# A change to a kernel

A Trainium2 kernel in raw Bass. Each change is traced through the code before it is run; then its result is given, and at the end why.

## The inputs

From the reference program:

~~~python
kernel_name = 'mk_cond_seq_d4_seqx_r8_5e3d57'
~~~

The reference program's inputs, by name, type and shape:

~~~text
x: float32 [32, 32, 128]
itok_B_0_15: int32 [32]
itok_B_0_7: int32 [32]
itok_B_0_2: int32 [32]
condB_theta: float32 [32]
condB_phi: float32 [32]
L0_cond_down_W: float32 [32, 128]
L0_cond_down_b: float32 [32]
L0_cond_up_W: float32 [128, 32]
L0_cond_up_b: float32 [128]
L0_cond_expert_W: float32 [16, 32, 32]
L0_cond_expert_b: float32 [16, 32]
L0_cond_domain_emb: float32 [16, 32]
L0_cond_ln_gamma: float32 [128]
L0_cond_ln_beta: float32 [128]
L1_cond_Wi: float32 [8, 128, 512]
L1_cond_bi: float32 [8, 512]
L1_cond_Wo: float32 [8, 512, 128]
L1_cond_bo: float32 [8, 128]
L1_cond_gamma: float32 [8, 128]
L1_cond_beta: float32 [8, 128]
L2_cond_w1_nr: float32 [128, 128]
L2_cond_b1_nr: float32 [128]
L2_cond_w2_nr: float32 [128, 128]
L2_cond_b2_nr: float32 [128]
L2_cond_w1_tsr: float32 [128, 128]
L2_cond_b1_tsr: float32 [128]
L2_cond_w2_tsr: float32 [128, 128]
L2_cond_b2_tsr: float32 [128]
L2_cond_w1_sr: float32 [128, 256]
L2_cond_b1_sr: float32 [256]
L2_cond_w2_sr: float32 [256, 128]
L2_cond_b2_sr: float32 [128]
L2_cond_w3_sr: float32 [128, 128]
L2_cond_b3_sr: float32 [128]
L2_cond_gamma: float32 [128]
L2_cond_beta: float32 [128]
~~~

## The kernel

This version passes the check below. Parts that the changes do not touch are left out, as marked.

~~~python
import concourse.bass as bass
from concourse import mybir
from contextlib import ExitStack
fp32 = mybir.dt.float32
i32 = mybir.dt.int32
ACT = mybir.ActivationFunctionType
ALU = mybir.AluOpType
AX = mybir.AxisListType
ENG = mybir.EngineType
P = 128
B, S, D = 32, 32, 128
NT = B * S // P
BT = P // S
HALF = NT // 2
HC = HALF * P
HB = B // 2
A, E0 = 32, 16
E1, I1 = 8, 512
NC1 = I1 // P
NW = (B + (BT - 1) * E1) // BT
PAD = B * S
WARM_UP = 9
NXS = 3
WROW = 8
HALF_PI = 1.5707963267948966
EPS0, EPS1, EPS2 = 1e-5, 1e-12, 1e-5
R_BI, R_BO, R_G1, R_BE1, R_G0, R_BE0, R_NR, R_TSR, R_SR, R_SR2, R_LAST = 0, 32, 40, 48, 56, 57, 58, 59, 60, 62, 63
NR = 66
L2_BANK = {(0, 0): 2, (0, 1): 3, (0, 2): 4, (0, 3): 5, (1, 0): 6, (1, 1): 7, (0, 4): 0,
           (1, 2): 1, (1, 3): 2, (1, 4): 4}
LAST_BANK = (3, 5, 6, 7)
L2_ORDER = [(0, 0), (0, 1), (0, 2), (0, 3), (1, 0), (1, 1), (0, 4), (1, 2), (1, 3), (1, 4)]
def conditional_layers(nc, x, idx_domain, idx_expert, idx_cond, theta, phi,
                       down_W, down_b, up_W, up_b, expert_W, expert_b, domain_emb, g0, be0,
                       Wi, bi, Wo, bo, g1, be1,
# ... lines 36 to 38 left out
    with ctx:
        def sb(name, shape, dt=fp32):
            return ctx.enter_context(nc.sbuf_tensor(name, shape, dt))
        def sem(name):
            return ctx.enter_context(nc.semaphore(name))
        x_tok = sb("x_tok", [P, NT, D])
        xT = sb("xT", [P, NT * P])
        x1T = sb("x1T", [P, PAD + BT * S])
        x2T = sb("x2T", [P, PAD + BT * S])
        x2rT = sb("x2rT", [P, NT * P])
        ident = sb("ident", [P, P])
        vec_rows = sb("vec_rows", [NR, P])
        vecT = sb("vecT", [P, NR])
        down_rows = sb("down_rows", [A, D])
        downT = sb("downT", [P, A])
        down_col = sb("down_col", [A, 1])
        up_rows = sb("up_rows", [P, A])
        upT = sb("upT", [A + 1, D])
        hid = sb("hid", [A, NT * P])
        hid2 = sb("hid2", [A + 1, NT * P])
# ... lines 59 to 72 left out
        before = sb("before", [B, B])
        ones = sb("ones", [B, B])
# ... lines 75 to 94 left out
        win_p = sb("win_p", [B, WROW], i32)
        win = sb("win", [1, NW * WROW], i32)
        bat_i = sb("bat_i", [P, B], i32)
        bat = sb("bat", [P, 3, B])
        quad = sb("quad", [P, BT])
        ang_q = sb("ang_q", [P, 2 * NT, BT])
        ang_t = sb("ang_t", [P, 2, NT])
        ang = sb("ang", [P, 8, NT])
        trig = sb("trig", [P, 8, NT])
        last_b = sb("last_b", [P, B])
        c_last = sb("c_last", [P, 2, B])
        mhalf = sb("mhalf", [P, HALF])
        stats = sb("stats", [P, 2, HALF, 6])
        mv = sb("mv", [P, 2, HALF, 2])
        vpe = sb("vpe", [P, 2, HALF])
        rstd = sb("rstd", [P, 2, HALF])
        r_sb = sb("r_sb", [P, NT, D])
        z0 = sb("z0", [P, NT, D])
        wi_st = sb("wi_st", [P, 3, I1])
        wo = sb("wo", [P, E1, NC1, D])
        hT = sb("hT", [P, 2, I1])
        xs = sb("xs", [P, NXS, P])
        xrT = sb("xrT", [P, 2, P])
        z1 = sb("z1", [P, 2, D])
        st1 = sb("st1", [P, 2, 6])
        mv1 = sb("mv1", [P, 2, 2])
        vpe1 = sb("vpe1", [P, 2, 1])
        rstd1 = sb("rstd1", [P, 2, 1])
        w1 = sb("w1", [P, 4, P])
        w2s = sb("w2s", [P, 2, P])
        w_last = sb("w_last", [P, 3, P])
        h2 = sb("h2", [P, 2, 4, HC])
        h3 = sb("h3", [P, 2, HC])
        g2r = sb("g2r", [P, D])
        be2r = sb("be2r", [P, D])
# ... lines 130 to 134 left out
        bank = [ctx.enter_context(nc.psum_tensor(f"bank{i}", [P, 512], fp32)) for i in range(8)]
        ld_dom, ld_exp, ld_bat, ld_cond = sem("ld_dom"), sem("ld_exp"), sem("ld_bat"), sem("ld_cond")
        ld_x = [sem(f"ld_x{i}") for i in range(2)]
        ld_vec, ld_du, ld_dcol, ld_upb = sem("ld_vec"), sem("ld_du"), sem("ld_dcol"), sem("ld_upb")
        ld_wg, ld_eb = sem("ld_wg"), sem("ld_eb")
        ld_wo, ld_l2, ld_rows = sem("ld_wo"), sem("ld_l2"), sem("ld_rows")
        ld_wi = [sem(f"ld_wi{i}") for i in range(3)]
        ld_win = sem("ld_win")
        stored = sem("stored")
        ident_ready, consts = sem("ident_ready"), sem("consts")
        idx_ready, before_ready, rank_psum, win_ready = (
            sem("idx_ready"), sem("before_ready"), sem("rank_psum"), sem("win_ready"))
        angles_ready, trig_ready = sem("angles_ready"), sem("trig_ready")
        small_psum, small_ready = sem("small_psum"), sem("small_ready")
# ... lines 149 to 151 left out
        o0_psum, mv_ready, rstd_ready = sem("o0_psum"), sem("mv_ready"), sem("rstd_ready")
        z0_ready, z0T_psum, x1_ready = sem("z0_ready"), sem("z0T_psum"), sem("x1_ready")
        xs_ready, up_done, gelu_done, xr_ready, down_done = (
            sem("xs_ready"), sem("up_done"), sem("gelu_done"), sem("xr_ready"), sem("down_done"))
        mv1_ready, rstd1_ready, z1_ready, z1T_done, x2_done = (
            sem("mv1_ready"), sem("rstd1_ready"), sem("z1_ready"), sem("z1T_done"), sem("x2_done"))
# ... lines 158 to 163 left out
        block = ctx.enter_context(nc.Block())
        def row(v):
            return v.rearrange("(a b) -> a b", a=1)
        def col(v):
            return v.rearrange("(a b) -> a b", b=1)
        def everywhere(v, parts):
            return row(v).to_broadcast([parts, v.shape[0]])
        def tiles(b):
            return bank[b].rearrange("p (k c) -> p k c", c=P)
        def win_values(engine, w, first, n, top):
            return nc.values_load_multi_w_load_instructions(
                win[0:1, w * WROW + first:w * WROW + first + n], engines=[engine], min_val=0, max_val=top,
                skip_runtime_bounds_check_because="computed on chip as sums of one-hot picks, within the range")[1]
        def window_columns(engine, w):
            return win_values(engine, w, 0, BT, PAD + (BT - 1) * S)
        def window_expert(engine, w):
            return win_values(engine, w, BT, 1, E1 - 1)[0]
        def fours(v, t):
            return v.rearrange("p t (q f) -> p t q f", f=4)[:, t, :, :]
        def trig4(k, t):
            return trig[:, None, k:k + 4, t].to_broadcast([P, D // 4, 4])
        def pairs(v, t):
            return v.rearrange("p t (q a f) -> p t q a f", a=2, f=2)[:, t, :, :, :]
        def trig2(f, t):
            return trig[:, None, 4 + f:8:2, t].to_broadcast([P, D // 4, 2])
        x_view = x.rearrange("(t r) s d -> (r s) t d", r=BT)
        out_view = out.rearrange("(t r) s d -> (r s) t d", r=BT)
        @block.sync
        def _(sp):
            sp.dma_start(dom_i[:, :], col(idx_domain)).then_inc(ld_dom, 16)
            sp.dma_start(exp_i[:, :], everywhere(idx_expert, B)).then_inc(ld_exp, 16)
            sp.dma_start(expcol_i[:, :], col(idx_expert)).then_inc(ld_exp, 16)
            for h in range(2):
                sp.dma_start(x_tok[:, h * HALF:(h + 1) * HALF, :],
                             x_view[:, h * HALF:(h + 1) * HALF, :]).then_inc(ld_x[h], 16)
            sp.dma_start(bat_i[:, :], everywhere(idx_cond, P)).then_inc(ld_cond, 16)
            for i, v in enumerate((theta, phi)):
                sp.dma_start(bat[:, 1 + i, :], everywhere(v, P)).then_inc(ld_bat, 16)
            sp.wait_ge(win_ready, 1)
            sp.dma_start(win.rearrange("a (w n) -> a w n", n=WROW), win_p[0:NW, :]).then_inc(ld_win, 16)
            sp.wait_ge(ld_win, 16)
            def load_wi(w):
                e = window_expert(ENG.SP, w)
                if w >= 3:
                    sp.wait_ge(up_done, w - 2)
                sp.dma_start(wi_st[:, w % 3, :],
                             Wi.rearrange("e h i -> (e h) i")[bass.ds(e * P, P), :]).then_inc(ld_wi[w % 3], 16)
            load_wi(0)
            for h in range(2):
                es = slice(h * E1 // 2, (h + 1) * E1 // 2)
                sp.dma_start(wo[:, es, :, :], Wo[es].rearrange("e (c i) h -> i e c h", i=P)).then_inc(ld_wo, 16)
            for w in range(1, NW):
                load_wi(w)
            for h in range(2):
                sp.wait_ge(y_ready, HALF * (h + 1))
                sp.dma_start(out_view[:, h * HALF:(h + 1) * HALF, :],
                             y[:, h * HALF:(h + 1) * HALF, :]).then_inc(stored, 16)
            sp.wait_ge(stored, 32)
        @block.tensor
        def _(pe):
            T = nc.tensor
            pe.wait_ge(ident_ready, 1)
            for _ in range(WARM_UP):
                T.matmul(bank[5][:, 0:P], ident[:, :], ident[:, :], start=True, stop=True)
            pe.wait_ge(before_ready, 1)
            T.matmul(bank[7][0:B, 0:B], ones[:, :], before[:, :], start=True, stop=True).then_inc(rank_psum, 1)
            for h in range(2):
                pe.wait_ge(ld_x[h], 16)
                for k in range(HALF):
                    last = T.transpose(bank[h][:, k * P:(k + 1) * P], x_tok[:, h * HALF + k, :], ident[:, :])
                last.then_inc(xT_psum, 1)
            pe.wait_ge(ld_du, 32)
            T.transpose(bank[6][:, 0:A], down_rows[:, :], ident[0:A, 0:A])
            T.transpose(bank[6][0:A, P:2 * P], up_rows[:, :], ident[:, :]).then_inc(small_psum, 1)
            pe.wait_ge(small_ready, 1)
            for h in range(2):
                pe.wait_ge(xT_ready, h + 1)
                T.matmul(bank[2 + h][0:A, :], downT[:, :], xT[:, h * HC:(h + 1) * HC],
                         start=True, stop=True).then_inc(hid_psum, 1)
            pe.wait_ge(ld_vec, 16 * 13)
            T.transpose(bank[6][:, 2 * P:2 * P + NR], vec_rows[:, :],
                        ident[0:NR, 0:NR]).then_inc(small_psum, 1)
            pe.wait_ge(wgT_ready, 1)
            for h in range(2):
                pe.wait_ge(hid_ready, h + 1)
                for k in range(HB):
                    b = h * HB + k
                    last = T.matmul(bank[4 + h][0:A, k * S:(k + 1) * S], wgT[:, :, b], hid[:, b * S:(b + 1) * S],
                                    start=True, stop=True)
                last.then_inc(hid2_psum, 1)
            for h in range(2):
                pe.wait_ge(hid2_ready, h + 1)
                for k in range(HALF):
                    t = h * HALF + k
                    last = T.matmul(bank[h][:, k * P:(k + 1) * P], hid2[:, t * P:(t + 1) * P], upT[:, :],
                                    start=True, stop=True)
                last.then_inc(o0_psum, 1)
            for h in range(2):
                pe.wait_ge(z0_ready, h + 1)
                for k in range(HALF):
                    last = T.transpose(bank[2 + h][:, k * P:(k + 1) * P], z0[:, h * HALF + k, :], ident[:, :])
                last.then_inc(z0T_psum, 1)
            def up(w):
                pe.wait_ge(ld_wi[w % 3], 16 * (w // 3 + 1))
                pe.wait_ge(xs_ready, w + 1)
                if w >= 2:
                    pe.wait_ge(gelu_done, w - 1)
                for c in range(NC1):
                    last = T.matmul(bank[4 + w % 2][:, c * P:(c + 1) * P], wi_st[:, w % 3, c * P:(c + 1) * P],
                                    xs[:, w % NXS, :], start=True, stop=True)
                last.then_inc(up_done, 1)
            def down(w, e):
                pe.wait_ge(xr_ready, w + 1)
                if w >= 2:
                    pe.wait_ge(z1_ready, w - 1)
                o = bank[6 + w % 2][:, 0:D]
                T.matmul(o, xrT[:, w % 2, :], ident[:, :], start=True, stop=False)
                pe.wait_ge(gelu_done, w + 1)
                for c in range(NC1):
                    last = T.matmul(o, hT[:, w % 2, c * P:(c + 1) * P], wo[:, bass.ds(e, 1), c, :],
                                    start=False, stop=(c == NC1 - 1))
                last.then_inc(down_done, 1)
            def backT(w):
                pe.wait_ge(z1_ready, w + 1)
                if w >= 2:
                    pe.wait_ge(x2_done, w - 1)
                T.transpose(bank[w % 2][:, 0:P], z1[:, w % 2, :], ident[:, :]).then_inc(z1T_done, 1)
            pe.wait_ge(ld_win, 16)
            for w in range(NW + 2):
                if w < NW:
                    e_next = window_expert(ENG.PE, w)
                    up(w)
                if 1 <= w <= NW:
                    if w == 1:
                        pe.wait_ge(ld_wo, 32)
                    down(w - 1, e_now)
                e_now = e_next
                if w >= 2:
                    backT(w - 2)
            pe.wait_ge(x2_done, NW)
            pe.wait_ge(ld_l2, 16 * 7)
            def first_layer(h, k):
                T.matmul(bank[L2_BANK[h, k]][:, :], w1[:, k, :], x2T[:, h * HC:(h + 1) * HC],
                         start=True, stop=True).then_inc(l2_psum, 1)
            def second_layer(h):
                b = bank[L2_BANK[h, 4]][:, :]
                T.matmul(b, w2s[:, 0, :], h2[:, h, 2, :], start=True, stop=False)
                T.matmul(b, w2s[:, 1, :], h2[:, h, 3, :], start=False, stop=True).then_inc(l2_psum, 1)
# ... lines 312 to 335 left out
        def _(act):
            V = nc.scalar
            act.dma_start(down_rows[:, :], down_W).then_inc(ld_du, 16)
            act.dma_start(up_rows[:, :], up_W).then_inc(ld_du, 16)
            act.dma_start(down_col[:, :], col(down_b)).then_inc(ld_dcol, 16)
            act.dma_start(upT[A:A + 1, :], row(up_b)).then_inc(ld_upb, 16)
            for r0, v in ((R_G0, row(g0)), (R_BE0, row(be0)),
                          (R_BI, bi.rearrange("e (c i) -> (e c) i", i=P)), (R_BO, bo), (R_G1, g1), (R_BE1, be1),
                          (R_NR, row(b1_nr)), (R_TSR, row(b1_tsr)),
                          (R_SR, b1_sr.rearrange("(a b) -> a b", b=P)), (R_SR2, row(b2_sr)),
                          (R_LAST, row(b2_nr)), (R_LAST + 1, row(b2_tsr)), (R_LAST + 2, row(b3_sr))):
                act.dma_start(vec_rows[r0:r0 + v.shape[0], :], v).then_inc(ld_vec, 16)
            for h in range(2):
                act.wait_ge(xT_psum, h + 1)
                V.copy(xT[:, h * HC:(h + 1) * HC], bank[h][:, :]).then_inc(xT_ready, 1)
            act.wait_ge(small_psum, 1)
            V.copy(downT[:, :], bank[6][:, 0:A])
            V.copy(upT[0:A, :], bank[6][0:A, P:2 * P]).then_inc(small_ready, 1)
            act.wait_ge(ld_dcol, 16)
            for h in range(2):
                act.wait_ge(hid_psum, h + 1)
                V.activation(hid[:, h * HC:(h + 1) * HC], bank[2 + h][0:A, :], ACT.Gelu,
                             bias=down_col[:, 0:1]).then_inc(hid_ready, 1)
            act.wait_ge(small_psum, 2)
            V.copy(vecT[:, :], bank[6][:, 2 * P:2 * P + NR]).then_inc(small_ready, 1)
            act.wait_ge(angles_ready, 1)
            V.activation(trig[:, :, :], ang[:, :, :], ACT.Sin).then_inc(trig_ready, 1)
            for k, v in ((0, w1_nr), (1, w1_tsr)):
                act.dma_start(w1[:, k, :], v).then_inc(ld_l2, 16)
            act.dma_start(w1[:, 2:4, :], w1_sr.rearrange("h (c k) -> h c k", k=P)).then_inc(ld_l2, 16)
            act.dma_start(w2s[:, :, :], w2_sr.rearrange("(c h) k -> h c k", h=P)).then_inc(ld_l2, 16)
            for k, v in enumerate((w2_nr, w2_tsr, w3_sr)):
                act.dma_start(w_last[:, k, :], v).then_inc(ld_l2, 16)
            for dst, v in ((g2r, g2), (be2r, be2)):
                act.dma_start(dst[:, :], everywhere(v, P)).then_inc(ld_rows, 16)
            act.wait_ge(small_ready, 2)
            act.wait_ge(z0T_psum, 1)
            V.activation(x1T[:, 0:HC], bank[2][:, :], ACT.Identity, bias=vecT[:, R_BE0:R_BE0 + 1],
                         scale=vecT[:, R_G0:R_G0 + 1]).then_inc(x1_ready, 1)
            act.wait_ge(ld_win, 16)
            for w in range(NW + 2):
                if w < NW:
                    e = window_expert(ENG.Activation, w)
                    act.wait_ge(up_done, w + 1)
                    if w >= 2:
                        act.wait_ge(down_done, w - 1)
                    for c in range(NC1):
                        last = V.activation(hT[:, w % 2, c * P:(c + 1) * P],
                                            bank[4 + w % 2][:, c * P:(c + 1) * P],
                                            ACT.Gelu, bias=vecT[:, bass.ds(e * NC1 + (R_BI + c), 1)])
                    last.then_inc(gelu_done, 1)
                if w >= 2 and w % 2:
                    v = w - 2
                    e = window_expert(ENG.Activation, v)
                    cols = window_columns(ENG.Activation, v)
                    act.wait_ge(z1T_done, v + 1)
                    act.wait_ge(x2_done, v)
                    for j, c in enumerate(cols):
                        last = V.activation(x2T[:, bass.ds(c, S)], bank[v % 2][:, j * S:(j + 1) * S], ACT.Identity,
                                            bias=vecT[:, bass.ds(e + R_BE1, 1)], scale=vecT[:, bass.ds(e + R_G1, 1)])
                    last.then_inc(x2_done, 1)
            for n, (h, k) in enumerate(L2_ORDER):
                act.wait_ge(l2_psum, n + 1)
                dst = h3[:, h, :] if k == 4 else h2[:, h, k, :]
                r = (R_NR, R_TSR, R_SR, R_SR + 1, R_SR2)[k]
                V.activation(dst, bank[L2_BANK[h, k]][:, :], ACT.Gelu, bias=vecT[:, r:r + 1]).then_inc(l2_gelu, 1)
        @block.vector
        def _(dve):
            V = nc.vector
            steps = [0]
            def then(ins):
                steps[0] += 1
                ins.then_inc(dstep, 1)
                dve.wait_ge(dstep, steps[0])
# ... lines 410 to 424 left out
            then(V.scalar_tensor_tensor(keycol[:, 1:2], keycol[:, 0:1], float(B), iota_p[:, :], ALU.mult, ALU.add))
            V.tensor_scalar(before[:, :], keys[:, :], keycol[:, 1:2], None, ALU.is_gt).then_inc(before_ready, 1)
            then(V.tensor_tensor(c_lt[:, :, :], exp_f[:, None, :].to_broadcast([B, E1 + 1, B]),
                                 iota_r[:, 0:E1 + 1, None].to_broadcast([B, E1 + 1, B]), ALU.is_lt))
            then(V.tensor_reduce(s_cum[:, :], c_lt[:, :, :], AX.X, ALU.add))
            then(V.tensor_tensor(n_e[:, :], s_cum[:, 1:E1 + 1], s_cum[:, 0:E1], ALU.subtract))
            then(V.scalar_tensor_tensor(c_nw[:, :, :], iota_r[:, None, 0:E1].to_broadcast([B, E1, E1]), float(BT),
                                        n_e[:, :, None].to_broadcast([B, E1, E1]), ALU.mult, ALU.is_lt))
            then(V.tensor_reduce(nw_e[:, :], c_nw[:, :, :], AX.X, ALU.add))
            dve.wait_ge(ld_wg, 16)
            then(V.tensor_scalar(wg[:, :, :], wg[:, :, :], dom[:, 2:3], None, ALU.mult))
            diagonal = wg.rearrange("b o a -> b (o a)")[:, ::A + 1]
            then(V.tensor_scalar(diagonal, diagonal, dom[:, 3:4], None, ALU.add))
# ... lines 438 to 462 left out
            for h in range(2):
                dve.wait_ge(hid2_psum, h + 1)
                V.tensor_tensor(hid2[0:A, h * HC:(h + 1) * HC].rearrange("o (b s) -> o b s", s=S),
                                bank[4 + h][0:A, :].rearrange("o (b s) -> o b s", s=S),
                                bsumT[:, h * HB:(h + 1) * HB, None].to_broadcast([A, HB, S]),
                                ALU.add).then_inc(hid2_ready, 1)
            dve.wait_ge(ld_bat, 32)
            then(V.tensor_tensor(ang_q[:, :, :], bat[:, 1:3, :].rearrange("p n (t r) -> p (n t) r", r=BT),
                                 quad[:, None, :].to_broadcast([P, 2 * NT, BT]), ALU.mult))
            then(V.tensor_reduce(ang_t.rearrange("p n t -> p (n t)"), ang_q[:, :, :], AX.X, ALU.add))
            for i in range(2):
                V.tensor_scalar(ang[:, 2 * i:2 * i + 2, :], ang_t[:, i:i + 1, :].to_broadcast([P, 2, NT]),
                                -1.0, HALF_PI, ALU.mult, ALU.add)
                V.tensor_copy(ang[:, 4 + 2 * i, :], ang_t[:, i, :])
                last = V.tensor_scalar(ang[:, 5 + 2 * i, :], ang_t[:, i, :], -1.0, None, ALU.mult)
            last.then_inc(angles_ready, 1)
            def statistics(n, h, b, residual):
                t0 = h * HALF
                if residual is not None:
                    then(V.tensor_tensor(r_sb[:, t0:t0 + HALF, :], tiles(b), residual, ALU.add))
                for k in range(HALF):
                    src = tiles(b)[:, k, :] if residual is None else r_sb[:, t0 + k, :]
                    last = V.bn_stats(stats[:, h, k, :], src)
                then(last)
                for k in range(HALF):
                    last = V.bn_aggr(mv[:, h, k, :], stats[:, h, k, :])
                last.then_inc(mv_ready, 1)
            for h in range(2):
                dve.wait_ge(o0_psum, h + 1)
                statistics(h, h, h, x_tok[:, h * HALF:(h + 1) * HALF, :])
            for h in range(2):
                dve.wait_ge(rstd_ready, h + 1)
                dve.wait_ge(mv_ready, h + 1)
                for k in range(HALF):
                    t = h * HALF + k
                    last = V.tensor_scalar(z0[:, t, :], r_sb[:, t, :], mv[:, h, k, 0:1], rstd[:, h, k:k + 1],
                                           ALU.subtract, ALU.mult)
                last.then_inc(z0_ready, 1)
            dve.wait_ge(small_ready, 2)
            dve.wait_ge(z0T_psum, 2)
            V.tensor_scalar(x1T[:, HC:2 * HC], bank[3][:, :], vecT[:, R_G0:R_G0 + 1],
                            vecT[:, R_BE0:R_BE0 + 1], ALU.mult, ALU.add).then_inc(x1_ready, 1)
            dve.wait_ge(ld_cond, 16)
            then(V.tensor_copy(bat[:, 0, :], bat_i[:, :]))
            then(V.tensor_scalar(last_b[:, :], bat[:, 0, :], 0.0, vecT[:, R_LAST:R_LAST + 1], ALU.is_equal, ALU.mult))
# ... lines 508 to 511 left out
            def residual(w, e):
                dve.wait_ge(xs_ready, w + 1)
                if w >= 2:
                    dve.wait_ge(down_done, w - 1)
                V.tensor_scalar(xrT[:, w % 2, :], xs[:, w % NXS, :], vecT[:, bass.ds(e + R_BO, 1)], None,
                                ALU.add).then_inc(xr_ready, 1)
            def norm_stats(w):
                dve.wait_ge(down_done, w + 1)
                then(V.bn_stats(st1[:, w % 2, :], bank[6 + w % 2][:, 0:D]))
                V.bn_aggr(mv1[:, w % 2, :], st1[:, w % 2, :]).then_inc(mv1_ready, 1)
            def normalize(w):
                dve.wait_ge(mv1_ready, w + 1)
                dve.wait_ge(rstd1_ready, w + 1)
                if w >= 2:
                    dve.wait_ge(z1T_done, w - 1)
                V.tensor_scalar(z1[:, w % 2, :], bank[6 + w % 2][:, 0:D], mv1[:, w % 2, 0:1],
                                rstd1[:, w % 2, 0:1], ALU.subtract, ALU.mult).then_inc(z1_ready, 1)
            def scatter(w, e, cols):
                dve.wait_ge(z1T_done, w + 1)
                if w:
                    dve.wait_ge(x2_done, w)
                for j, c in enumerate(cols):
                    last = V.tensor_scalar(x2T[:, bass.ds(c, S)], bank[w % 2][:, j * S:(j + 1) * S],
                                           vecT[:, bass.ds(e + R_G1, 1)], vecT[:, bass.ds(e + R_BE1, 1)],
                                           ALU.mult, ALU.add)
                last.then_inc(x2_done, 1)
            dve.wait_ge(ld_win, 16)
            for w in range(NW + 2):
                if w < NW:
                    residual(w, window_expert(ENG.DVE, w))
                if 1 <= w <= NW:
                    norm_stats(w - 1)
                if w >= 2 and w % 2 == 0:
                    scatter(w - 2, window_expert(ENG.DVE, w - 2), window_columns(ENG.DVE, w - 2))
                if 1 <= w <= NW:
                    normalize(w - 1)
            def mask(h, c, t, n):
                dve.wait_ge(l2_gelu, n)
                t3 = t.rearrange("p (b s) -> p b s", s=S)
                V.scalar_tensor_tensor(t3, bat[:, 0, h * HB:(h + 1) * HB, None].to_broadcast([P, HB, S]), float(c),
                                       t3, ALU.is_equal, ALU.mult).then_inc(masked, 1)
            def l2_stats(g):
                dve.wait_ge(last_psum, g + 1)
# ... lines 555 to 606 left out
        def _(pool):
            V = nc.gpsimd
            steps = [0]
            def then(ins):
                steps[0] += 1
                ins.then_inc(pstep, 1)
                pool.wait_ge(pstep, steps[0])
# ... lines 614 to 627 left out
            V.affine_select(quad[:, :], quad[:, :], [[S, BT]], ALU.is_ge, 0.0, base=S - 1,
                            channel_multiplier=-1).then_inc(consts, 1)
            pool.wait_ge(idx_ready, 1)
            for dst, src, done in ((wg.rearrange("b o a -> b (o a)"), expert_W.rearrange("e o a -> e (o a)"), ld_wg),
                                   (eb_rows, expert_b, ld_eb), (emb_rows, domain_emb, ld_eb)):
                pool.indirect_dma_start(out=dst[:, :], out_offset=None, in_=src,
                                        in_offset=bass.IndirectOffsetOnAxis(ap=dom_idx[:, 0:1], axis=0)
                                        ).then_inc(done, 16)
            def rstd_of(n, h, ks, eps):
                pool.wait_ge(mv_ready, n + 1)
                then(V.tensor_scalar(vpe[:, h, ks], mv[:, h, ks, 1], eps, None, ALU.add))
                V.tensor_tensor(rstd[:, h, ks], vpe[:, h, ks], mhalf[:, ks], ALU.pow).then_inc(rstd_ready, 1)
            for h in range(2):
                rstd_of(h, h, slice(0, HALF), EPS0)
            pool.wait_ge(ld_win, 16)
            pool.wait_ge(x1_ready, 2)
            def gather(w):
                cols = window_columns(ENG.Pool, w)
                if w >= NXS:
                    pool.wait_ge(up_done, w - NXS + 1)
                    pool.wait_ge(xr_ready, w - NXS + 1)
                for j, c in enumerate(cols):
                    last = V.tensor_copy(xs[:, w % NXS, j * S:(j + 1) * S], x1T[:, bass.ds(c, S)])
                last.then_inc(xs_ready, 1)
# ... lines 652 to 670 left out
_INS = ['x', 'itok_B_0_15', 'itok_B_0_7', 'itok_B_0_2', 'condB_theta', 'condB_phi',
# ... lines 672 to 678 left out
def kernel(**inputs):
# ... lines 680 to 684 left out
    for name in _INS:
        a = np.ascontiguousarray(inputs[name])
        arrays[f"in_{name}"] = a
        args.append(nc.dram_tensor(f"in_{name}", a.shape, mybir.dt.from_np(a.dtype), kind="ExternalInput").ap())
    out = nc.dram_tensor("out_x", (B, S, D), fp32, kind="ExternalOutput").ap()
# ... lines 690 to 692 left out
~~~

## The check

Each version is built for the chip and then run in the instruction-level simulator with its race detector on. The run must end, and the outputs must be finite and agree with the reference within bounds. A version can fail by a data race, a semaphore race, a deadlock, NaN or inf, wrong values, a read of memory that it has not written, or a refusal by the build. The simulator fills memory that was never written with NaN and refuses most reads of bytes that still belong to an earlier tile. The race detector takes semaphore waits and drains, with what follows from them, as order. Queue order serves between TensorE's matmuls and transposes, except in the row-tile case below; on another engine it does not order a compute instruction's write after an earlier compute instruction's read, whatever the distance. It also counts as data races, when nothing orders them, two engines on one PSUM bank and 32-partition quadrant, reads included; two matmuls from different row tiles of one tiling mode into one bank and quadrant; and two Pool instructions in which different Q7 cores both read or both write the same 16 partitions, the cores being counted from each operand's start partition. A wait on an engine's compute instruction covers its earlier compute instructions. Most reads of SBUF or PSUM bytes last written under another tensor's name are refused, padding included.

## Change 1, to the kernel above

~~~diff
--- before.py
+++ after.py
@@ -20,6 +20,7 @@
 NW = (B + (BT - 1) * E1) // BT
 PAD = B * S
 WARM_UP = 9
+LAG = 3
 NXS = 3
 WROW = 8
 HALF_PI = 1.5707963267948966
@@ -29,6 +30,7 @@
 L2_BANK = {(0, 0): 2, (0, 1): 3, (0, 2): 4, (0, 3): 5, (1, 0): 6, (1, 1): 7, (0, 4): 0,
            (1, 2): 1, (1, 3): 2, (1, 4): 4}
 LAST_BANK = (3, 5, 6, 7)
+L0_BANK = (0, 2, 1, 3)
 L2_ORDER = [(0, 0), (0, 1), (0, 2), (0, 3), (1, 0), (1, 1), (0, 4), (1, 2), (1, 3), (1, 4)]
 def conditional_layers(nc, x, idx_domain, idx_expert, idx_cond, theta, phi,
                        down_W, down_b, up_W, up_b, expert_W, expert_b, domain_emb, g0, be0,
@@ -103,19 +105,19 @@
         trig = sb("trig", [P, 8, NT])
         last_b = sb("last_b", [P, B])
         c_last = sb("c_last", [P, 2, B])
+        warm = sb("warm", [1, 1])
         mhalf = sb("mhalf", [P, HALF])
         stats = sb("stats", [P, 2, HALF, 6])
         mv = sb("mv", [P, 2, HALF, 2])
         vpe = sb("vpe", [P, 2, HALF])
         rstd = sb("rstd", [P, 2, HALF])
-        r_sb = sb("r_sb", [P, NT, D])
         z0 = sb("z0", [P, NT, D])
         wi_st = sb("wi_st", [P, 3, I1])
         wo = sb("wo", [P, E1, NC1, D])
         hT = sb("hT", [P, 2, I1])
         xs = sb("xs", [P, NXS, P])
         xrT = sb("xrT", [P, 2, P])
-        z1 = sb("z1", [P, 2, D])
+        z1 = sb("z1", [P, LAG, D])
         st1 = sb("st1", [P, 2, 6])
         mv1 = sb("mv1", [P, 2, 2])
         vpe1 = sb("vpe1", [P, 2, 1])
@@ -170,6 +172,10 @@
             return row(v).to_broadcast([parts, v.shape[0]])
         def tiles(b):
             return bank[b].rearrange("p (k c) -> p k c", c=P)
+        def tile0(t):
+            return tiles(L0_BANK[t // 2])[:, t % 2, :]
+        def up_chunk(w, c):
+            return bank[2 + 2 * (w % 2) + c // 2][:, (c % 2) * P:(c % 2 + 1) * P]
         def win_values(engine, w, first, n, top):
             return nc.values_load_multi_w_load_instructions(
                 win[0:1, w * WROW + first:w * WROW + first + n], engines=[engine], min_val=0, max_val=top,
@@ -191,28 +197,43 @@
         @block.sync
         def _(sp):
             sp.dma_start(dom_i[:, :], col(idx_domain)).then_inc(ld_dom, 16)
+            sp.dma_start(x_tok[:, 0:HALF, :], x_view[:, 0:HALF, :]).then_inc(ld_x[0], 16)
             sp.dma_start(exp_i[:, :], everywhere(idx_expert, B)).then_inc(ld_exp, 16)
             sp.dma_start(expcol_i[:, :], col(idx_expert)).then_inc(ld_exp, 16)
-            for h in range(2):
-                sp.dma_start(x_tok[:, h * HALF:(h + 1) * HALF, :],
-                             x_view[:, h * HALF:(h + 1) * HALF, :]).then_inc(ld_x[h], 16)
-            sp.dma_start(bat_i[:, :], everywhere(idx_cond, P)).then_inc(ld_cond, 16)
+            sp.dma_start(x_tok[:, HALF:NT, :], x_view[:, HALF:NT, :]).then_inc(ld_x[1], 16)
             for i, v in enumerate((theta, phi)):
                 sp.dma_start(bat[:, 1 + i, :], everywhere(v, P)).then_inc(ld_bat, 16)
-            sp.wait_ge(win_ready, 1)
-            sp.dma_start(win.rearrange("a (w n) -> a w n", n=WROW), win_p[0:NW, :]).then_inc(ld_win, 16)
-            sp.wait_ge(ld_win, 16)
+            sp.dma_start(bat_i[:, :], everywhere(idx_cond, P)).then_inc(ld_cond, 16)
+            for r0, v in ((R_G0, row(g0)), (R_BE0, row(be0)),
+                          (R_BI, bi.rearrange("e (c i) -> (e c) i", i=P)), (R_BO, bo), (R_G1, g1), (R_BE1, be1),
+                          (R_NR, row(b1_nr)), (R_TSR, row(b1_tsr)),
+                          (R_SR, b1_sr.rearrange("(a b) -> a b", b=P)), (R_SR2, row(b2_sr)),
+                          (R_LAST, row(b2_nr)), (R_LAST + 1, row(b2_tsr)), (R_LAST + 2, row(b3_sr))):
+                sp.dma_start(vec_rows[r0:r0 + v.shape[0], :], v).then_inc(ld_vec, 16)
+            def load_wo(h):
+                es = slice(h * E1 // 2, (h + 1) * E1 // 2)
+                sp.dma_start(wo[:, es, :, :], Wo[es].rearrange("e (c i) h -> i e c h", i=P)).then_inc(ld_wo, 16)
             def load_wi(w):
                 e = window_expert(ENG.SP, w)
                 if w >= 3:
-                    sp.wait_ge(up_done, w - 2)
+                    sp.wait_ge(up_done, 2 * (w - 2))
                 sp.dma_start(wi_st[:, w % 3, :],
                              Wi.rearrange("e h i -> (e h) i")[bass.ds(e * P, P), :]).then_inc(ld_wi[w % 3], 16)
+            load_wo(0)
+            sp.wait_ge(ld_win, 16)
             load_wi(0)
-            for h in range(2):
-                es = slice(h * E1 // 2, (h + 1) * E1 // 2)
-                sp.dma_start(wo[:, es, :, :], Wo[es].rearrange("e (c i) h -> i e c h", i=P)).then_inc(ld_wo, 16)
-            for w in range(1, NW):
+            load_wi(1)
+            load_wo(1)
+            load_wi(2)
+            for k, v in ((0, w1_nr), (1, w1_tsr)):
+                sp.dma_start(w1[:, k, :], v).then_inc(ld_l2, 16)
+            sp.dma_start(w1[:, 2:4, :], w1_sr.rearrange("h (c k) -> h c k", k=P)).then_inc(ld_l2, 16)
+            sp.dma_start(w2s[:, :, :], w2_sr.rearrange("(c h) k -> h c k", h=P)).then_inc(ld_l2, 16)
+            for k, v in enumerate((w2_nr, w2_tsr, w3_sr)):
+                sp.dma_start(w_last[:, k, :], v).then_inc(ld_l2, 16)
+            for dst, v in ((g2r, g2), (be2r, be2)):
+                sp.dma_start(dst[:, :], everywhere(v, P)).then_inc(ld_rows, 16)
+            for w in range(3, NW):
                 load_wi(w)
             for h in range(2):
                 sp.wait_ge(y_ready, HALF * (h + 1))
@@ -225,24 +246,22 @@
             pe.wait_ge(ident_ready, 1)
             for _ in range(WARM_UP):
                 T.matmul(bank[5][:, 0:P], ident[:, :], ident[:, :], start=True, stop=True)
-            pe.wait_ge(before_ready, 1)
-            T.matmul(bank[7][0:B, 0:B], ones[:, :], before[:, :], start=True, stop=True).then_inc(rank_psum, 1)
             for h in range(2):
                 pe.wait_ge(ld_x[h], 16)
                 for k in range(HALF):
                     last = T.transpose(bank[h][:, k * P:(k + 1) * P], x_tok[:, h * HALF + k, :], ident[:, :])
                 last.then_inc(xT_psum, 1)
-            pe.wait_ge(ld_du, 32)
-            T.transpose(bank[6][:, 0:A], down_rows[:, :], ident[0:A, 0:A])
-            T.transpose(bank[6][0:A, P:2 * P], up_rows[:, :], ident[:, :]).then_inc(small_psum, 1)
+                if h == 0:
+                    pe.wait_ge(ld_du, 32)
+                    T.transpose(bank[6][:, 0:A], down_rows[:, :], ident[0:A, 0:A])
+                    T.transpose(bank[6][0:A, P:2 * P], up_rows[:, :], ident[:, :]).then_inc(small_psum, 1)
             pe.wait_ge(small_ready, 1)
             for h in range(2):
                 pe.wait_ge(xT_ready, h + 1)
                 T.matmul(bank[2 + h][0:A, :], downT[:, :], xT[:, h * HC:(h + 1) * HC],
                          start=True, stop=True).then_inc(hid_psum, 1)
-            pe.wait_ge(ld_vec, 16 * 13)
-            T.transpose(bank[6][:, 2 * P:2 * P + NR], vec_rows[:, :],
-                        ident[0:NR, 0:NR]).then_inc(small_psum, 1)
+            pe.wait_ge(before_ready, 1)
+            T.matmul(bank[7][0:B, 0:B], ones[:, :], before[:, :], start=True, stop=True).then_inc(rank_psum, 1)
             pe.wait_ge(wgT_ready, 1)
             for h in range(2):
                 pe.wait_ge(hid_ready, h + 1)
@@ -251,35 +270,42 @@
                     last = T.matmul(bank[4 + h][0:A, k * S:(k + 1) * S], wgT[:, :, b], hid[:, b * S:(b + 1) * S],
                                     start=True, stop=True)
                 last.then_inc(hid2_psum, 1)
+            pe.wait_ge(ld_vec, 16 * 13)
+            T.transpose(bank[6][:, 2 * P:2 * P + NR], vec_rows[:, :],
+                        ident[0:NR, 0:NR]).then_inc(small_psum, 1)
+            pe.wait_ge(small_ready, 2)
             for h in range(2):
                 pe.wait_ge(hid2_ready, h + 1)
                 for k in range(HALF):
                     t = h * HALF + k
-                    last = T.matmul(bank[h][:, k * P:(k + 1) * P], hid2[:, t * P:(t + 1) * P], upT[:, :],
-                                    start=True, stop=True)
-                last.then_inc(o0_psum, 1)
+                    o = tile0(t)
+                    T.matmul(o, xT[:, t * P:(t + 1) * P], ident[:, :], start=True, stop=False)
+                    last = T.matmul(o, hid2[:, t * P:(t + 1) * P], upT[:, :], start=False, stop=True)
+                    if k % 2:
+                        last.then_inc(o0_psum, 1)
             for h in range(2):
                 pe.wait_ge(z0_ready, h + 1)
                 for k in range(HALF):
-                    last = T.transpose(bank[2 + h][:, k * P:(k + 1) * P], z0[:, h * HALF + k, :], ident[:, :])
+                    last = T.transpose(bank[4 + h][:, k * P:(k + 1) * P], z0[:, h * HALF + k, :], ident[:, :])
                 last.then_inc(z0T_psum, 1)
             def up(w):
                 pe.wait_ge(ld_wi[w % 3], 16 * (w // 3 + 1))
                 pe.wait_ge(xs_ready, w + 1)
                 if w >= 2:
-                    pe.wait_ge(gelu_done, w - 1)
+                    pe.wait_ge(gelu_done, 2 * (w - 1))
                 for c in range(NC1):
-                    last = T.matmul(bank[4 + w % 2][:, c * P:(c + 1) * P], wi_st[:, w % 3, c * P:(c + 1) * P],
+                    last = T.matmul(up_chunk(w, c), wi_st[:, w % 3, c * P:(c + 1) * P],
                                     xs[:, w % NXS, :], start=True, stop=True)
-                last.then_inc(up_done, 1)
+                    if c % 2:
+                        last.then_inc(up_done, 1)
             def down(w, e):
                 pe.wait_ge(xr_ready, w + 1)
                 if w >= 2:
                     pe.wait_ge(z1_ready, w - 1)
                 o = bank[6 + w % 2][:, 0:D]
                 T.matmul(o, xrT[:, w % 2, :], ident[:, :], start=True, stop=False)
-                pe.wait_ge(gelu_done, w + 1)
                 for c in range(NC1):
+                    pe.wait_ge(gelu_done, 2 * w + c // 2 + 1)
                     last = T.matmul(o, hT[:, w % 2, c * P:(c + 1) * P], wo[:, bass.ds(e, 1), c, :],
                                     start=False, stop=(c == NC1 - 1))
                 last.then_inc(down_done, 1)
@@ -287,9 +313,9 @@
                 pe.wait_ge(z1_ready, w + 1)
                 if w >= 2:
                     pe.wait_ge(x2_done, w - 1)
-                T.transpose(bank[w % 2][:, 0:P], z1[:, w % 2, :], ident[:, :]).then_inc(z1T_done, 1)
+                T.transpose(bank[w % 2][:, 0:P], z1[:, w % LAG, :], ident[:, :]).then_inc(z1T_done, 1)
             pe.wait_ge(ld_win, 16)
-            for w in range(NW + 2):
+            for w in range(NW + LAG):
                 if w < NW:
                     e_next = window_expert(ENG.PE, w)
                     up(w)
@@ -298,8 +324,8 @@
                         pe.wait_ge(ld_wo, 32)
                     down(w - 1, e_now)
                 e_now = e_next
-                if w >= 2:
-                    backT(w - 2)
+                if w >= LAG:
+                    backT(w - LAG)
             pe.wait_ge(x2_done, NW)
             pe.wait_ge(ld_l2, 16 * 7)
             def first_layer(h, k):
@@ -339,18 +365,17 @@
             act.dma_start(up_rows[:, :], up_W).then_inc(ld_du, 16)
             act.dma_start(down_col[:, :], col(down_b)).then_inc(ld_dcol, 16)
             act.dma_start(upT[A:A + 1, :], row(up_b)).then_inc(ld_upb, 16)
-            for r0, v in ((R_G0, row(g0)), (R_BE0, row(be0)),
-                          (R_BI, bi.rearrange("e (c i) -> (e c) i", i=P)), (R_BO, bo), (R_G1, g1), (R_BE1, be1),
-                          (R_NR, row(b1_nr)), (R_TSR, row(b1_tsr)),
-                          (R_SR, b1_sr.rearrange("(a b) -> a b", b=P)), (R_SR2, row(b2_sr)),
-                          (R_LAST, row(b2_nr)), (R_LAST + 1, row(b2_tsr)), (R_LAST + 2, row(b3_sr))):
-                act.dma_start(vec_rows[r0:r0 + v.shape[0], :], v).then_inc(ld_vec, 16)
+            act.wait_ge(consts, 1)
+            V.activation(warm[:, :], quad[0:1, 0:1], ACT.Sin)
             for h in range(2):
                 act.wait_ge(xT_psum, h + 1)
                 V.copy(xT[:, h * HC:(h + 1) * HC], bank[h][:, :]).then_inc(xT_ready, 1)
-            act.wait_ge(small_psum, 1)
-            V.copy(downT[:, :], bank[6][:, 0:A])
+                if h == 0:
+                    act.wait_ge(small_psum, 1)
+                    V.copy(downT[:, :], bank[6][:, 0:A]).then_inc(small_ready, 1)
             V.copy(upT[0:A, :], bank[6][0:A, P:2 * P]).then_inc(small_ready, 1)
+            act.wait_ge(angles_ready, 1)
+            V.activation(trig[:, :, :], ang[:, :, :], ACT.Sin).then_inc(trig_ready, 1)
             act.wait_ge(ld_dcol, 16)
             for h in range(2):
                 act.wait_ge(hid_psum, h + 1)
@@ -358,41 +383,33 @@
                              bias=down_col[:, 0:1]).then_inc(hid_ready, 1)
             act.wait_ge(small_psum, 2)
             V.copy(vecT[:, :], bank[6][:, 2 * P:2 * P + NR]).then_inc(small_ready, 1)
-            act.wait_ge(angles_ready, 1)
-            V.activation(trig[:, :, :], ang[:, :, :], ACT.Sin).then_inc(trig_ready, 1)
-            for k, v in ((0, w1_nr), (1, w1_tsr)):
-                act.dma_start(w1[:, k, :], v).then_inc(ld_l2, 16)
-            act.dma_start(w1[:, 2:4, :], w1_sr.rearrange("h (c k) -> h c k", k=P)).then_inc(ld_l2, 16)
-            act.dma_start(w2s[:, :, :], w2_sr.rearrange("(c h) k -> h c k", h=P)).then_inc(ld_l2, 16)
-            for k, v in enumerate((w2_nr, w2_tsr, w3_sr)):
-                act.dma_start(w_last[:, k, :], v).then_inc(ld_l2, 16)
-            for dst, v in ((g2r, g2), (be2r, be2)):
-                act.dma_start(dst[:, :], everywhere(v, P)).then_inc(ld_rows, 16)
-            act.wait_ge(small_ready, 2)
+            act.wait_ge(small_ready, 3)
             act.wait_ge(z0T_psum, 1)
-            V.activation(x1T[:, 0:HC], bank[2][:, :], ACT.Identity, bias=vecT[:, R_BE0:R_BE0 + 1],
+            V.activation(x1T[:, 0:HC], bank[4][:, :], ACT.Identity, bias=vecT[:, R_BE0:R_BE0 + 1],
                          scale=vecT[:, R_G0:R_G0 + 1]).then_inc(x1_ready, 1)
             act.wait_ge(ld_win, 16)
-            for w in range(NW + 2):
+            for w in range(NW + LAG):
+                v = w - LAG
+                scatters = v >= 0 and v % 2
+                if scatters:
+                    e_old, cols = window_expert(ENG.Activation, v), window_columns(ENG.Activation, v)
                 if w < NW:
                     e = window_expert(ENG.Activation, w)
-                    act.wait_ge(up_done, w + 1)
                     if w >= 2:
                         act.wait_ge(down_done, w - 1)
                     for c in range(NC1):
-                        last = V.activation(hT[:, w % 2, c * P:(c + 1) * P],
-                                            bank[4 + w % 2][:, c * P:(c + 1) * P],
-                                            ACT.Gelu, bias=vecT[:, bass.ds(e * NC1 + (R_BI + c), 1)])
-                    last.then_inc(gelu_done, 1)
-                if w >= 2 and w % 2:
-                    v = w - 2
-                    e = window_expert(ENG.Activation, v)
-                    cols = window_columns(ENG.Activation, v)
+                        act.wait_ge(up_done, 2 * w + c // 2 + 1)
+                        last = V.activation(hT[:, w % 2, c * P:(c + 1) * P], up_chunk(w, c), ACT.Gelu,
+                                            bias=vecT[:, bass.ds(e * NC1 + (R_BI + c), 1)])
+                        if c % 2:
+                            last.then_inc(gelu_done, 1)
+                if scatters:
                     act.wait_ge(z1T_done, v + 1)
                     act.wait_ge(x2_done, v)
                     for j, c in enumerate(cols):
                         last = V.activation(x2T[:, bass.ds(c, S)], bank[v % 2][:, j * S:(j + 1) * S], ACT.Identity,
-                                            bias=vecT[:, bass.ds(e + R_BE1, 1)], scale=vecT[:, bass.ds(e + R_G1, 1)])
+                                            bias=vecT[:, bass.ds(e_old + R_BE1, 1)],
+                                            scale=vecT[:, bass.ds(e_old + R_G1, 1)])
                     last.then_inc(x2_done, 1)
             for n, (h, k) in enumerate(L2_ORDER):
                 act.wait_ge(l2_psum, n + 1)
@@ -431,6 +448,16 @@
             then(V.scalar_tensor_tensor(c_nw[:, :, :], iota_r[:, None, 0:E1].to_broadcast([B, E1, E1]), float(BT),
                                         n_e[:, :, None].to_broadcast([B, E1, E1]), ALU.mult, ALU.is_lt))
             then(V.tensor_reduce(nw_e[:, :], c_nw[:, :, :], AX.X, ALU.add))
+            dve.wait_ge(ld_bat, 32)
+            then(V.tensor_tensor(ang_q[:, :, :], bat[:, 1:3, :].rearrange("p n (t r) -> p (n t) r", r=BT),
+                                 quad[:, None, :].to_broadcast([P, 2 * NT, BT]), ALU.mult))
+            then(V.tensor_reduce(ang_t.rearrange("p n t -> p (n t)"), ang_q[:, :, :], AX.X, ALU.add))
+            for i in range(2):
+                V.tensor_scalar(ang[:, 2 * i:2 * i + 2, :], ang_t[:, i:i + 1, :].to_broadcast([P, 2, NT]),
+                                -1.0, HALF_PI, ALU.mult, ALU.add)
+                V.tensor_copy(ang[:, 4 + 2 * i, :], ang_t[:, i, :])
+                last = V.tensor_scalar(ang[:, 5 + 2 * i, :], ang_t[:, i, :], -1.0, None, ALU.mult)
+            last.then_inc(angles_ready, 1)
             dve.wait_ge(ld_wg, 16)
             then(V.tensor_scalar(wg[:, :, :], wg[:, :, :], dom[:, 2:3], None, ALU.mult))
             diagonal = wg.rearrange("b o a -> b (o a)")[:, ::A + 1]
@@ -466,41 +493,25 @@
                                 bank[4 + h][0:A, :].rearrange("o (b s) -> o b s", s=S),
                                 bsumT[:, h * HB:(h + 1) * HB, None].to_broadcast([A, HB, S]),
                                 ALU.add).then_inc(hid2_ready, 1)
-            dve.wait_ge(ld_bat, 32)
-            then(V.tensor_tensor(ang_q[:, :, :], bat[:, 1:3, :].rearrange("p n (t r) -> p (n t) r", r=BT),
-                                 quad[:, None, :].to_broadcast([P, 2 * NT, BT]), ALU.mult))
-            then(V.tensor_reduce(ang_t.rearrange("p n t -> p (n t)"), ang_q[:, :, :], AX.X, ALU.add))
-            for i in range(2):
-                V.tensor_scalar(ang[:, 2 * i:2 * i + 2, :], ang_t[:, i:i + 1, :].to_broadcast([P, 2, NT]),
-                                -1.0, HALF_PI, ALU.mult, ALU.add)
-                V.tensor_copy(ang[:, 4 + 2 * i, :], ang_t[:, i, :])
-                last = V.tensor_scalar(ang[:, 5 + 2 * i, :], ang_t[:, i, :], -1.0, None, ALU.mult)
-            last.then_inc(angles_ready, 1)
-            def statistics(n, h, b, residual):
-                t0 = h * HALF
-                if residual is not None:
-                    then(V.tensor_tensor(r_sb[:, t0:t0 + HALF, :], tiles(b), residual, ALU.add))
+            for h in range(2):
                 for k in range(HALF):
-                    src = tiles(b)[:, k, :] if residual is None else r_sb[:, t0 + k, :]
-                    last = V.bn_stats(stats[:, h, k, :], src)
+                    dve.wait_ge(o0_psum, 2 * h + k // 2 + 1)
+                    last = V.bn_stats(stats[:, h, k, :], tile0(h * HALF + k))
                 then(last)
                 for k in range(HALF):
                     last = V.bn_aggr(mv[:, h, k, :], stats[:, h, k, :])
                 last.then_inc(mv_ready, 1)
             for h in range(2):
-                dve.wait_ge(o0_psum, h + 1)
-                statistics(h, h, h, x_tok[:, h * HALF:(h + 1) * HALF, :])
-            for h in range(2):
                 dve.wait_ge(rstd_ready, h + 1)
                 dve.wait_ge(mv_ready, h + 1)
                 for k in range(HALF):
                     t = h * HALF + k
-                    last = V.tensor_scalar(z0[:, t, :], r_sb[:, t, :], mv[:, h, k, 0:1], rstd[:, h, k:k + 1],
+                    last = V.tensor_scalar(z0[:, t, :], tile0(t), mv[:, h, k, 0:1], rstd[:, h, k:k + 1],
                                            ALU.subtract, ALU.mult)
                 last.then_inc(z0_ready, 1)
-            dve.wait_ge(small_ready, 2)
+            dve.wait_ge(small_ready, 3)
             dve.wait_ge(z0T_psum, 2)
-            V.tensor_scalar(x1T[:, HC:2 * HC], bank[3][:, :], vecT[:, R_G0:R_G0 + 1],
+            V.tensor_scalar(x1T[:, HC:2 * HC], bank[5][:, :], vecT[:, R_G0:R_G0 + 1],
                             vecT[:, R_BE0:R_BE0 + 1], ALU.mult, ALU.add).then_inc(x1_ready, 1)
             dve.wait_ge(ld_cond, 16)
             then(V.tensor_copy(bat[:, 0, :], bat_i[:, :]))
@@ -522,9 +533,9 @@
             def normalize(w):
                 dve.wait_ge(mv1_ready, w + 1)
                 dve.wait_ge(rstd1_ready, w + 1)
-                if w >= 2:
-                    dve.wait_ge(z1T_done, w - 1)
-                V.tensor_scalar(z1[:, w % 2, :], bank[6 + w % 2][:, 0:D], mv1[:, w % 2, 0:1],
+                if w >= LAG:
+                    dve.wait_ge(z1T_done, w - LAG + 1)
+                V.tensor_scalar(z1[:, w % LAG, :], bank[6 + w % 2][:, 0:D], mv1[:, w % 2, 0:1],
                                 rstd1[:, w % 2, 0:1], ALU.subtract, ALU.mult).then_inc(z1_ready, 1)
             def scatter(w, e, cols):
                 dve.wait_ge(z1T_done, w + 1)
@@ -536,13 +547,16 @@
                                            ALU.mult, ALU.add)
                 last.then_inc(x2_done, 1)
             dve.wait_ge(ld_win, 16)
-            for w in range(NW + 2):
+            for w in range(NW + LAG):
+                scatters = w >= LAG and (w - LAG) % 2 == 0
+                if scatters:
+                    e_old, cols = window_expert(ENG.DVE, w - LAG), window_columns(ENG.DVE, w - LAG)
                 if w < NW:
                     residual(w, window_expert(ENG.DVE, w))
                 if 1 <= w <= NW:
                     norm_stats(w - 1)
-                if w >= 2 and w % 2 == 0:
-                    scatter(w - 2, window_expert(ENG.DVE, w - 2), window_columns(ENG.DVE, w - 2))
+                if scatters:
+                    scatter(w - LAG, e_old, cols)
                 if 1 <= w <= NW:
                     normalize(w - 1)
             def mask(h, c, t, n):
@@ -633,6 +647,8 @@
                 pool.indirect_dma_start(out=dst[:, :], out_offset=None, in_=src,
                                         in_offset=bass.IndirectOffsetOnAxis(ap=dom_idx[:, 0:1], axis=0)
                                         ).then_inc(done, 16)
+            pool.wait_ge(win_ready, 1)
+            pool.dma_start(win.rearrange("a (w n) -> a w n", n=WROW), win_p[0:NW, :]).then_inc(ld_win, 16)
             def rstd_of(n, h, ks, eps):
                 pool.wait_ge(mv_ready, n + 1)
                 then(V.tensor_scalar(vpe[:, h, ks], mv[:, h, ks, 1], eps, None, ALU.add))
@@ -644,7 +660,7 @@
             def gather(w):
                 cols = window_columns(ENG.Pool, w)
                 if w >= NXS:
-                    pool.wait_ge(up_done, w - NXS + 1)
+                    pool.wait_ge(up_done, 2 * (w - NXS + 1))
                     pool.wait_ge(xr_ready, w - NXS + 1)
                 for j, c in enumerate(cols):
                     last = V.tensor_copy(xs[:, w % NXS, j * S:(j + 1) * S], x1T[:, bass.ds(c, S)])
~~~

### Trace

1. Hunks in order.
   - `LAG = 3` and `L0_BANK = (0, 2, 1, 3)` are added.
   - `warm` is new, `r_sb` goes, and `z1` has three slots. `tile0` and `up_chunk` are new; the latter spans banks 2 to 5.
   - SP: loads are reordered, `vec_rows` and the layer-2 weights come from ACT, the `win` copy leaves, and `up_done` counts two per window.
   - PE: `rank` and the `vec_rows` transpose move later, the small transposes move earlier, x is added in PSUM through `xT`, z0T goes to banks 4 and 5, and `up`, `down` and `backT` are recounted.
   - ACT: a warm Sin is added, `small_ready` now counts to 3, trig comes earlier, and gelu is signalled per half.
   - DVE: the angles move up, statistics read PSUM, and the scatter lag is 3.
   - Pool: it issues the `win` DMA, and `gather` is recounted.

2. Does `small_ready` still name the right copy? ACT increments it after downT (1), upT (2) and vecT (3). PE waits 1 before using `downT` and 2 before using `upT`. ACT and DVE wait 3 before using `vecT`. All increments come from ACT in order. The counts match.

3. Bank 6: PE writes columns 0:32 and 128:256, signals `small_psum` 1, and ACT reads them. The later `vec_rows` transpose enters the same bank. Could it meet the upT copy? PE has passed `pe.wait_ge(hid_ready, h + 1)` with h=1, and ACT issues the Gelu that signals it after the upT copy; a wait on an instruction covers earlier ones. That line separates them.

4. Start-up cycle? ACT waits `consts`, then `xT_psum` 1, then `small_psum` 1; PE gives both inside h=0. ACT then needs `xT_psum` 2, given by the h=1 transposes without any ACT wait.
   ACT next waits `angles_ready`. DVE reaches the angles after `nw_e`, with printed waits only on loads. PE issues `rank` after `small_ready` 1, `xT_ready` 2 and `before_ready` 1; ACT signals the first two before its angle wait, and DVE signals `before_ready` ahead of the angles. PE's `hid2` then needs `hid_ready`, which follows trig. No loop appears.

5. The angles read `quad`, which Pool writes and signals through `consts`. DVE's wait on `consts` is in left-out lines; the Pool-side iotas used earlier (`iota_p`, `iota_r`) suggest that it stands above, but the exact line is unseen. ACT's `act.wait_ge(consts, 1)` covers `quad` if the printed increment is the only one; other increments, if any, are left out. `warm` is written and has no printed reader.

6. Pool `win` DMA: Pool waits `win_ready` after issuing the `wg`, `eb` and `emb` gathers, so DVE's `ld_wg` can be met. Could `win_ready` come after DVE's statistics and block `rstd_of`? The printed DVE lines from hid2 through x1T contain no such increment; its place is left out. The four lines left out after `last_b` precede `dve.wait_ge(ld_win, 16)`, and lines 438 to 462 are the larger gap, ahead of hid2. `ld_win` has one increment source, and every reader waits 16.

7. Layer 0 accumulation. NT=8, HALF=4. Tiles 0,1 use bank 0; 2,3 bank 2; 4,5 bank 1; 6,7 bank 3. For t=0, `T.matmul(o, xT..., ident, start=True, stop=False)` writes x, then hid2 adds. For t=1 the start clears the bits of the whole bank, but the Trainium skill's PSUM page says that bits, not data, are cleared, and t=0 is complete, so its sum stays. No two groups are open together.
   The first matmul has K=128 and the second K=33, both starting at partition 0. These are not two row tiles of one tiling mode. Shapes are [128,128] each, and the bits set by the first cover all four quadrants.

8. Earlier readers of these banks: ACT read banks 0 and 1 (`xT_ready` 2) and banks 2 and 3 (`hid_ready` 2). PE waited for all of them. DVE waits `2 * h + k // 2 + 1`: k=0 gives 1, k=2 gives 2; h=1 gives 3 and 4. Odd k signals after both tiles of a bank, so DVE never reads a bank that PE is still filling.

9. z0 reads `tile0(t)` with mv and rstd in SBUF, one PSUM tensor, which is legal on VectorE. z0T enters banks 4 and 5, last read by DVE for hid2 and covered by `hid2_ready` 2. ACT reads bank 4 after `z0T_psum` 1 while PE may write bank 5: different banks.

10. `up(0)` writes banks 2 and 3; z0's reads ended by `z0_ready` 2, which PE waited for. `up(1)` writes 4 and 5; the x1T reads ended by `x1_ready` 2, through Pool's gather and `xs_ready`. `backT(0)` and `backT(1)` use 0 and 1, also freed by `z0_ready` 2. `down(0)` uses bank 6 after `xr_ready` 1, behind DVE's wait for `small_ready` 3.

11. Two-per-window counts.
    - w=2: `up` waits `gelu_done` 2, which is gelu(0) complete.
    - w=5: `load_wi` waits `up_done` 6, so up(2) has released slot 2; `gather(5)` waits 6 as well, plus `xr_ready` 3.
    - gelu(5) waits 11 then 12; down(5) waits `gelu_done` 11 for c=0,1 and 12 for c=2,3.
    - w=13 ends with 28 on both. PE writes the second bank while ACT reads the first, never the same one.

12. LAG ring: NW=14, loops run to w=16. normalize(3) waits `z1T_done` 1, so backT(0) released slot 0; normalize(13) waits 11, backT(10), slot 1. PE trip w runs up(w), down(w-1), backT(w-3). At w=6, down(5) needs normalize(3), from DVE trip 4, which needs backT(0), PE trip 3. At w=16 backT(13) needs `x2_done` 12, scatter(11), from ACT trip 14. The progress is acyclic.

13. Scatters: DVE takes v even on w=3,5,…,15; ACT v odd on w=4,…,16. Each waits `x2_done` v, so overlapping `x2T` writes are ordered and 14 increments result. ACT keeps `e_old` and `cols` apart from the gelu's `e`. On PE, `e_now` at w=14 is the expert of window 13.

14. Same-engine write after read: `mv1[:, w % 2]` is rewritten after `down_done` w+1; down(w) waited `z1_ready` w-1, the end of normalize(w-2). That closes it.

15. Removed names: `r_sb` and `statistics` could be used in the left-out part of `l2_stats` or `l2_out`; those lines are unseen. `last_psum` per g and the four-entry `LAST_BANK` suggest finer groups than `statistics` handled.

16. Moved loads keep one semaphore each: `ld_vec` 13 × 16 and `ld_l2` 7 × 16 all from SP. Their destinations had no earlier reader. `ld_upb` has no printed wait, but every left-out DVE wait before hid2 still precedes PE's `hid2_ready`. SBUF shrinks.

17. No printed line yields a fault. The riskiest new access is the in-PSUM residual read by DVE from banks 0 to 3, closed by `dve.wait_ge(o0_psum, 2 * h + k // 2 + 1)`; its reuse by `up(0)` is closed by `z0_ready`. What stays open is unseen: the `consts` ordering for the earlier `quad` read, and leftover uses of the removed names. The forecast is a pass.

Verdict before the run: it passes the check (chance of passing: 82 in 100).

### Result

The version passed the check.

## Why change 1 passed

A near version failed with a data race:

~~~text
PsumBankConflict: PSUM bank conflict (core 0): DVE READ(bank0) and the earlier PE WRITE(bank0) both use PSUM bank 0, partitions 0-31, and nothing orders them: the earlier instruction is PE instruction #62 and engine DVE is only synchronized with PE instructions through #57.
Prior Instruction I-318 :  PE Matmult out=[dt.float32@bank0_set+384:[[512, 128], [1, 128]]] in=[dt.float32@ident_set:[[128, 128], [1, 128]], dt.float32@xT_set+384:[[1024, 128], [1, 128]]] start_tensor_calc=True stop_tensor_calc=False tile_size=(128, 128) tile_position=(0, 0) 
[cut]
~~~

From that version to this one (the hunks that bear on the fault; 7 others are left out):

~~~diff
--- before.py
+++ after.py
@@ -31,4 +31,5 @@
            (1, 2): 1, (1, 3): 2, (1, 4): 4}
 LAST_BANK = (3, 5, 6, 7)
+L0_BANK = (0, 2, 1, 3)
 L2_ORDER = [(0, 0), (0, 1), (0, 2), (0, 3), (1, 0), (1, 1), (0, 4), (1, 2), (1, 3), (1, 4)]
 def conditional_layers(nc, x, idx_domain, idx_expert, idx_cond, theta, phi,
@@ -172,4 +173,8 @@
         def tiles(b):
             return bank[b].rearrange("p (k c) -> p k c", c=P)
+        def tile0(t):
+            return tiles(L0_BANK[t // 2])[:, t % 2, :]
+        def up_chunk(w, c):
+            return bank[2 + 2 * (w % 2) + c // 2][:, (c % 2) * P:(c % 2 + 1) * P]
         def win_values(engine, w, first, n, top):
             return nc.values_load_multi_w_load_instructions(
@@ -274,11 +279,13 @@
                 for k in range(HALF):
                     t = h * HALF + k
-                    o = bank[h][:, k * P:(k + 1) * P]
+                    o = tile0(t)
                     T.matmul(o, xT[:, t * P:(t + 1) * P], ident[:, :], start=True, stop=False)
-                    T.matmul(o, hid2[:, t * P:(t + 1) * P], upT[:, :], start=False, stop=True).then_inc(o0_psum, 1)
+                    last = T.matmul(o, hid2[:, t * P:(t + 1) * P], upT[:, :], start=False, stop=True)
+                    if k % 2:
+                        last.then_inc(o0_psum, 1)
             for h in range(2):
                 pe.wait_ge(z0_ready, h + 1)
                 for k in range(HALF):
-                    last = T.transpose(bank[2 + h][:, k * P:(k + 1) * P], z0[:, h * HALF + k, :], ident[:, :])
+                    last = T.transpose(bank[4 + h][:, k * P:(k + 1) * P], z0[:, h * HALF + k, :], ident[:, :])
                 last.then_inc(z0T_psum, 1)
             def up(w):
@@ -483,10 +494,8 @@
                                 bsumT[:, h * HB:(h + 1) * HB, None].to_broadcast([A, HB, S]),
                                 ALU.add).then_inc(hid2_ready, 1)
-            def tile0(h, k):
-                return tiles(h)[:, k, :]
             for h in range(2):
                 for k in range(HALF):
-                    dve.wait_ge(o0_psum, h * HALF + k + 1)
-                    last = V.bn_stats(stats[:, h, k, :], tile0(h, k))
+                    dve.wait_ge(o0_psum, 2 * h + k // 2 + 1)
+                    last = V.bn_stats(stats[:, h, k, :], tile0(h * HALF + k))
                 then(last)
                 for k in range(HALF):
~~~

The easiest place to break was layer 0, where PE's in-PSUM residual sum overlaps DVE's statistics. `L0_BANK = (0, 2, 1, 3)` puts tiles 0 and 1 in bank 0, 2 and 3 in bank 2, 4 and 5 in bank 1, 6 and 7 in bank 3. PE signals `o0_psum` only at `if k % 2`, after both tiles of a bank, and DVE waits `2 * h + k // 2 + 1`. When DVE reads bank 0, PE can only be in bank 2 or later.

The near version kept four tiles in one bank, `bank[h][:, k * P:(k + 1) * P]`, and signalled each tile. Its message names PE #62, writing bank 0 at +384 from `xT` +384: the start matmul of t=3. DVE was synchronized only through #57, likely tile 0's second matmul if the numbers are consecutive, so the reader is likely `bn_stats` of tile 0. The columns are disjoint; the bank and quadrant are shared.

The rule is in the check and in the Trainium skill's PSUM page: two engines must not access one bank and 32-partition quadrant at once, whatever the columns. The skill calls it a hardware error with wrong reads, so the hazard is real on the chip. The near version on a chip: not run.

The trace in hindsight. Step 8 decided it: it ran the `o0_psum` counts 1, 2, 3, 4 and tied each signal to a whole bank; step 7 set out the tile map. One slip, in step 4: "with printed waits only on loads" is false, since `then` also waits on `dstep`; that is DVE's own counter, so no loop follows. Steps 5, 6, 15 and 16 rested partly on left-out lines: the place of DVE's `consts` wait, of `win_ready`, leftover uses of `r_sb` or `statistics`, and the `ld_upb` wait. For the simulator the pass settles these. The reader of bank 7 after `rank` is not printed, and the trace did not check it before `down(1)`.

To carry over. When a change makes one engine read PSUM tiles while TensorE is still producing later ones, check that each signal covers a whole bank, because disjoint columns of one bank and quadrant still conflict.
